# A change to a kernel

A Trainium2 kernel in raw Bass. Each change is traced through the code before it is run; then its result is given, and at the end why.

## The inputs

From the reference program:

~~~python
kernel_name = 'mk_seq_postln_d1_jaxref_r4_ab91af'
_drawn_inputs = setup_inputs
def setup_inputs(seed: int=0):
    np.random.seed(seed)
    _w = jnp.asarray
    def _L0_attn_setup():
        import jax, jax.numpy as jnp
        import numpy as np
        H, HKV, HD = (16, 4, 128)
        def _rope(x, cos, sin):
            xr = x.reshape(*x.shape[:-1], HD // 2, 2)
            a, b = (xr[..., 0], xr[..., 1])
            c = cos[None, :, None, :]
            s = sin[None, :, None, :]
            return jnp.stack([a * c - b * s, a * s + b * c], axis=-1).reshape(x.shape)
        key = jax.random.key(seed)
        ks = jax.random.split(key, 5)
        B, T, C = (2, 512, 512)
        std = 0.02
        return {'x': jax.random.normal(ks[0], (B, T, C), jnp.float32), 'Wq': jax.random.normal(ks[1], (C, H * HD), jnp.float32) * std, 'bq': jnp.zeros((H * HD,), jnp.float32), 'Wk': jax.random.normal(ks[2], (C, HKV * HD), jnp.float32) * std, 'bk': jnp.zeros((HKV * HD,), jnp.float32), 'Wv': jax.random.normal(ks[3], (C, HKV * HD), jnp.float32) * std, 'bv': jnp.zeros((HKV * HD,), jnp.float32), 'Wo': jax.random.normal(ks[4], (H * HD, C), jnp.float32) * std, 'bo': jnp.zeros((C,), jnp.float32)}
    _L0_attn_in = _L0_attn_setup()
    def _L0_ffn_setup():
        import jax, jax.numpy as jnp
        import numpy as np
        TOP_K = 8
        CAPACITY = 256
        key = jax.random.key(seed)
        k1, k2, k3, k4 = jax.random.split(key, 4)
        B, S, H, E, I = (2, 256, 512, 64, 192)
        hidden_states = jax.random.normal(k1, (B, S, H), dtype=jnp.float32)
        router_weight = jax.random.normal(k2, (E, H), dtype=jnp.float32) * 0.02
        gate_up_proj = jax.random.normal(k3, (E, H, 2 * I), dtype=jnp.float32) * 0.02
        down_proj = jax.random.normal(k4, (E, I, H), dtype=jnp.float32) * 0.02
        return {'hidden_states': hidden_states, 'router_weight': router_weight, 'gate_up_proj': gate_up_proj, 'down_proj': down_proj}
    _L0_ffn_in = _L0_ffn_setup()
    _d = {'L0_attn_x': _L0_attn_in['x'], 'L0_attn_Wq': _L0_attn_in['Wq'], 'L0_attn_bq': _L0_attn_in['bq'], 'L0_attn_Wk': _L0_attn_in['Wk'], 'L0_attn_bk': _L0_attn_in['bk'], 'L0_attn_Wv': _L0_attn_in['Wv'], 'L0_attn_bv': _L0_attn_in['bv'], 'L0_attn_Wo': _L0_attn_in['Wo'], 'L0_attn_bo': _L0_attn_in['bo'], 'L0_ffn_router_weight': _L0_ffn_in['router_weight'], 'L0_ffn_gate_up_proj': _L0_ffn_in['gate_up_proj'], 'L0_ffn_down_proj': _L0_ffn_in['down_proj']}
    _x0 = _d['L0_attn_x']
    _d['L0_attn_x'] = jax.random.normal(jax.random.fold_in(jax.random.key(seed), 1), (1, 2048, 512), dtype=_x0.dtype)
    del _x0
    return _d
def setup_inputs(seed=0):
    import zlib
    import numpy as np
    out = dict(_drawn_inputs(seed))
    spreads = {'L0_attn_bq': (0.0, 0.8),
     'L0_attn_bk': (0.0, 0.8),
     'L0_attn_bv': (0.0, 0.1),
     'L0_attn_bo': (0.0, 0.1)}
    factors = {'L0_attn_Wq': 3.572,
     'L0_attn_Wk': 3.514,
     'L0_ffn_router_weight': 5.471,
     'L0_ffn_gate_up_proj': 4.936,
     'L0_ffn_down_proj': 4.934}
    for name, (base, spread) in spreads.items():
        noise = np.random.default_rng([zlib.crc32(name.encode()), seed]).standard_normal(out[name].shape)
        drawn = base * np.exp(spread * noise) if base else spread * noise
        out[name] = jnp.asarray(drawn.astype(out[name].dtype))
    for name, factor in factors.items():
        out[name] = (out[name] * factor).astype(out[name].dtype)
    return out
~~~

## The kernel

This version passes the check below. Parts that the changes do not touch are left out, as marked.

~~~python
import itertools
from contextlib import ExitStack
from dataclasses import dataclass
from typing import Callable
import numpy as np
import concourse.bass as bass
from concourse import mybir
F32 = mybir.dt.float32
F32R = mybir.dt.float32r
BF16 = mybir.dt.bfloat16
F16 = mybir.dt.float16
I32 = mybir.dt.int32
# ... lines 13 to 15 left out
AX_X = mybir.AxisListType.X
P = 128
T = 2048
C = 512
H, HKV, HD = 16, 4, 128
G = H // HKV
E, TOPK, CAP = 64, 8, 256
I = 192
IT = I - P
NB = T // P
NC = C // P
# ... lines 27 to 29 left out
HI, LO = 0, 1
# ... lines 31 to 53 left out
class Place:
    def __init__(self, nc, prefix, base):
        self.nc, self.prefix, self.base, self.end = nc, prefix, base, 0
    def __call__(self, name, shape, dt=F32, kb=None):
        at = self.end if kb is None else int(kb * 1024)
# ... lines 59 to 63 left out
        self.end = at + -(-size // 32) * 32
        return self.nc.alloc_sbuf_tensor_at(self.prefix + name, shape, dt, offset=self.base + at)
def keep_busy(nc, n, bank, ident):
    for _ in range(n):
        nc.tensor.matmul(bank, ident, ident, start=True, stop=True)
def stage_project(nc, base, own, sems, passed, x, wqk, wv, bv, cos, sin, ident_d, mask_d, qk_d, v_d):
    NH = H + HKV
    with ExitStack() as ctx:
# ... lines 72 to 76 left out
        ident, maskf, identb, maskb = own.ident, own.maskf, own.identb, own.maskb
# ... lines 78 to 115 left out
        def sync(sp, preload):
            sp.dma_start(ident[:], ident_d).then_inc(ident_in, 16)
# ... lines 118 to 173 left out
        def tensor(pe):
            def transposes(tb, k, i, early):
# ... lines 176 to 178 left out
                for c in range(NC):
                    last = nc.tensor.transpose(pt[k][:, c, :], xraw[k][:, c * P:(c + 1) * P], ident[:])
# ... lines 181 to 205 left out
            keep_busy(nc, 7, pq[0][:, 0:P], rs[0][:, 0:P])
# ... lines 207 to 209 left out
            keep_busy(nc, 15, pq[0][:, 0:P], ident[:])
# ... lines 211 to 238 left out
        def scalar(act):
# ... lines 240 to 290 left out
            nc.scalar.copy(identb[:], ident[:]).then_inc(own.mask_ready, 1)
            act.wait_ge(own.mask_in, 16)
            nc.scalar.copy(maskb[:], maskf[:]).then_inc(own.mask_ready, 1)
# ... lines 294 to 339 left out
            def step(i, first):
                for k in range(2):
                    tb = i * 2 + k
                    x_lo(tb + 2, k)
                    v_bias(tb, k, first)
                    keep_lo(tb + 2, k)
                    v_lo_part(tb, k)
            step(0, True)
            with dve.Fori(1, NB // 2 - 1) as i:
                step(i, False)
            def weights_lo(n, k):
                dve.wait_ge(w_hi, n + 1)
                nc.vector.tensor_copy(bias_v[k][:], w_raw[k][:, NC * P:])
                nc.vector.tensor_tensor(w_s[k][LO][:], w_raw[k][:, 0:NC * P], w_s[k][HI][:].bitcast(F32), ALU.subtract
                                        ).then_inc(w_lo, 1)
            def rotate(q, n, head, t, first):
                k, cols = t % 2, slice(t * 512, (t + 1) * 512)
                if t == 0:
                    dve.wait_ge(w_lo, n + 1)
                dve.wait_ge(q_swap, q + 1)
                nc.vector.scalar_tensor_tensor(rc[k][:], pq[t][:], bias_v[head][:], cosT[:, cols], ALU.add, ALU.mult)
                nc.vector.tensor_tensor(rs[k][:], sw[k][:], sinT[:, cols], ALU.mult).then_inc(q_prod, 1)
            def join(q, t, first):
                k = t % 2
                if not first:
                    dve.wait_ge(q_hi, q - (NT - 1))
                wait_alone(dve, passed, q_prod, q + 1)
                nc.vector.tensor_tensor(qr[t][:], rc[k][:], rs[k][:], ALU.add).then_inc(q_rot, 1)
            def q_lo_part(q, k, t):
                dve.wait_ge(q_hi, q + 1)
                nc.vector.tensor_tensor(qout[k][:, t, LO, :], qr[t][:], qout[k][:, t, HI, :].bitcast(F32),
                                        ALU.subtract).then_inc(q_lo, 1)
            weights_lo(0, 0)
            for k in range(2):
                v_bias(NB - 2 + k, k, False)
                v_lo_part(NB - 2 + k, k)
            dve.wait_ge(const_in, 32)
            def head_step(i, first, last=False):
                for k in range(2):
                    n = i * 2 + k
                    for t in range(NT):
                        rotate(n * NT + t, n, k, t, first and k == 0)
                        if t >= 2:
                            q_lo_part(n * NT + (t - 2), k, t - 2)
                        elif k > 0:
                            q_lo_part(n * NT + (t - 2), 0, t + NT - 2)
                        elif not first:
                            q_lo_part(n * NT + (t - 2), 1, t + NT - 2)
                        join(n * NT + t, t, first and k == 0)
                        if t == 0 and not (last and k == 1):
                            weights_lo(n + 1, 1 - k)
            head_step(0, True)
            with dve.Fori(1, NH // 2 - 1) as i:
                head_step(i, False)
            head_step(NH // 2 - 1, False, last=True)
            for t in (NT - 2, NT - 1):
                q_lo_part(NH * NT - NT + t, 1, t)
        def gpsimd(pool):
            def keep_hi(i, first):
                for k in range(2):
                    wait_alone(pool, passed, xt_hi, i * 2 + (k + 1))
                    nc.gpsimd.tensor_copy(xT[HI][:, :, bass.ds((i * 2 + k) * P, P)], xt[k][HI][:].bitcast(F32)
                                          ).then_inc(hi_kept, 1)
            loop(pool, NB // 2, keep_hi)
    return Programs(sync, tensor, scalar, vector, gpsimd), stored
def stage_attend(nc, base, own, sems, passed, qk_d, v_d, o_d, wo, wo_raw, wo_in, wo_last, wo_last_in):
    U = NB * G
    ALL = HKV * U
    QUADS = ALL // G
    HEAD_QUADS = U // G
    blk = lambda u: u % U // G
    width = lambda u: (blk(u) + 1) * P
    ngrp = lambda u: 1 if width(u) <= 1024 else 2
    nblk = lambda f: f % HEAD_QUADS + 1
    npieces = lambda f: -(-nblk(f) // 4)
    SG = [0, *itertools.accumulate(ngrp(u) for u in range(ALL))]
    PG = [0, *itertools.accumulate(npieces(f) for f in range(QUADS))]
    PIECE = [(f, t) for f in range(QUADS) for t in range(npieces(f))]
    HEAD_GROUPS, HEAD_PIECES = SG[U], PG[HEAD_QUADS]
    KEEP = 8
# ... lines 420 to 432 stand in the diff
        f, k = divmod(i - TURN, G)
        n = npieces(f)
        return [(PG[f] + r // G, r % G) for r in range(k * n, (k + 1) * n)]
    def first_block(f, t):
        return t * nblk(f) // npieces(f)
    def in_piece(m):
        f, t = PIECE[m]
        return first_block(f, t + 1) - first_block(f, t)
    def out_step(f):
        return f * G + TURN + G + (3 // npieces(f + 1) if f + 1 < QUADS else 0)
    OUT = {out_step(f): f for f in range(QUADS)}
    LAST = out_step(QUADS - 1) + 1
    with ExitStack() as ctx:
        sb = Place(nc, "p2_", base)
        def ps(name, shape):
            return ctx.enter_context(nc.psum_tensor("p2_" + name, shape, F32))
        def sem(name):
            return sems.enter_context(nc.semaphore("p2_" + name))
        ident, maskf, identb, maskb = own.ident, own.maskf, own.identb, own.maskb
        kT = sb("kT", [P, NT, 2, 512], F32R, kb=3)
        v = sb("v", [P, NB, 2, HD], F32R)
        q = [sb(f"q{k}", [P, G, 2, 512], F32R, kb=(35, 167)[k]) for k in range(2)]
        prob = [sb(f"prob{k}", [P, T], kb=51 + 8 * k) for k in range(KEEP)]
        pT = [[sb(f"pT{k}{s}", [P, 4, G, P], F32R) for s in "hl"] for k in range(2)]
        oT = [sb(f"oT{k}", [P, G, 2, P], F32R) for k in range(2)]
        assert sb.end <= 159 * 1024
        k_next = sb("k_next", [P, 2, 512], F32R, kb=159)
        v_next = sb("v_next", [P, 4, 2, HD], F32R)
        assert sb.end == 167 * 1024
        sb.end = 2 * 1024 + 256
        nmax, nmax1 = sb("nmax", [P, KEEP]), sb("nmax1", [P, KEEP])
        nm = sb("nm", [P, KEEP])
        rsum = sb("rsum", [P, KEEP, 2])
        part = sb("part", [P, KEEP])
        den = sb("den", [P, KEEP])
# ... lines 468 to 473 stand in the diff
        next_in, k_first, v_first = sem("next_in"), sem("k_first"), sem("v_first")
        k_in = [None] + [sem(f"k_in{c}") for c in range(1, NT)]
        v_in = [None] + [sem(f"v_in{c}") for c in range(1, NT)]
        q_in = [sem(f"q_in{k}") for k in range(2)]
        scored, max_part, max_ready, exped = sem("scored"), sem("max_part"), sem("max_ready"), sem("exped")
        den_ready, inv_ready, normed = sem("den_ready"), sem("inv_ready"), sem("normed")
        turned, turn_hi, turn_lo = sem("turned"), sem("turn_hi"), sem("turn_lo")
        weighed, o_hi, o_lo = sem("weighed"), sem("o_hi"), sem("o_lo")
        o_out = [sem(f"o_out{k}") for k in range(2)]
        def load_q(sp, j, tc):
            sp.dma_start(q[tc % 2][:].bitcast(F32), qk_d[bass.ds(j * G + HKV, G), :, tc]
                         .rearrange("g p h t -> p g h t")).then_inc(q_in[tc % 2], 16)
        def load_next(sp, j):
            sp.dma_start(k_next[:].bitcast(F32), qk_d[bass.ds(j, 1), :, 0].rearrange("o p h t -> (o p) h t")
                         ).then_inc(next_in, 16)
            sp.dma_start(v_next[:].bitcast(F32), v_d[0:4, bass.ds(j, 1)].rearrange("b o p h d -> (o p) b h d")
                         ).then_inc(next_in, 16)
        def load_k(sp, j, c):
            sp.dma_start(kT[:, c].bitcast(F32), qk_d[bass.ds(j, 1), :, c].rearrange("o p h t -> (o p) h t")
                         ).then_inc(k_in[c], 16)
        def load_v(sp, j, c):
            sp.dma_start(v[:, c * 4:(c + 1) * 4, :, :].bitcast(F32), v_d[c * 4:(c + 1) * 4, bass.ds(j, 1)]
                         .rearrange("b o p h d -> (o p) b h d")).then_inc(v_in[c], 16)
        def first_k(sp):
            sp.dma_start(kT[:, 0].bitcast(F32), qk_d[0, :, 0]).then_inc(k_in0, 16)
        def first_v(sp):
            sp.dma_start(v[:, 0:4].bitcast(F32), v_d[0:4, 0].rearrange("b p h d -> p b h d")).then_inc(v_in0, 16)
        preload = (first_k, lambda sp: load_q(sp, 0, 0), first_v, lambda sp: load_k(sp, 0, 1),
                   lambda sp: load_v(sp, 0, 1), lambda sp: load_q(sp, 0, 1))
        def sync(sp, stored, first_blocks):
            def store(j, b):
                sp.wait_ge(o_lo, j * HEAD_QUADS + (b + 1 + FREE))
                sp.dma_start(o_d[b, :, bass.ds(j, 1)].rearrange("p o g h t -> p (o g) h t"),
                             oT[b % 2][:].bitcast(F32)).then_inc(o_out[b % 2], 16)
            def head(j, first=False, last=False):
                if first:
                    stored(sp)
                else:
                    sp.wait_ge(scored, j * HEAD_GROUPS)
                    load_k(sp, j, 1)
                    load_q(sp, j, 1)
                    store(j - 1, NB - 2)
                    store(j - 1, NB - 1)
                    sp.wait_ge(weighed, j * HEAD_PIECES + FREE)
                    load_v(sp, j, 1)
                for b in range(NB - 2):
                    store(j, b)
                    if b in (0, 4):
                        load_k(sp, j, 2 + b // 4)
                    if b in (2, 6):
                        load_v(sp, j, 2 + b // 4)
                    if b == 3:
                        if not first:
                            sp.wait_ge(k_first, j)
                            sp.wait_ge(v_first, j)
                        if not last:
                            load_next(sp, j + 1)
                        else:
                            sp.dma_start(wo_last[:], wo[:, WO_EARLY:, :]).then_inc(wo_last_in, 16)
                    if b in (1, 5, 9):
                        tc = b // 4
                        sp.wait_ge(scored, j * HEAD_GROUPS + SG[16 * tc + 16])
                        if tc < 2:
                            load_q(sp, j, tc + 2)
                        elif not last:
                            load_q(sp, j + 1, 0)
                        else:
                            for k in range(2):
                                sp.wait_ge(o_out[k], j * 8 * HEAD_QUADS + 16)
                            first_blocks[0](sp)
            head(0, first=True)
            with sp.Fori(1, HKV - 1) as j:
                head(j)
            sp.dma_start(wo_raw[:], wo[:, 0:WO_EARLY, :]).then_inc(wo_in, 16)
            head(HKV - 1, last=True)
            sp.wait_ge(turned, G * PG[QUADS - 1])
            first_blocks[1](sp)
            for b in (NB - 2, NB - 1):
                store(HKV - 1, b)
            for k in range(2):
                sp.wait_ge(o_out[k], 8 * QUADS)
        def tensor(pe):
            def scores(u, a):
                j, b, g, tc = u // U, blk(u), u % G, u % U // 16
                if u == 0:
                    pe.wait_ge(k_in0, 16)
                elif u % U == 0:
                    pe.wait_ge(k_first, j)
                elif u % 16 == 0 and a == 0:
                    pe.wait_ge(k_in[tc], j * 16 + 16)
                if a == 0 and u % 16 == 0:
                    pe.wait_ge(q_in[tc % 2], j * 32 + (16 + 16 * (tc // 2)))
# ... lines 566 to 580 stand in the diff
                u = f * G + g
                pe.wait_ge(normed, SG[u] + (first_block(f, t + 1) - 1) // 8 + 1)
                pe.wait_ge(turn_lo, m * G + g + 1)
                for n in range(in_piece(m)):
                    s = first_block(f, t) + n
                    mm = nc.tensor.transpose(TP[g % 2][:, n, :], prob[u % KEEP][:, s * P:(s + 1) * P], ident[:])
                mm.then_inc(turned, 1)
            def weigh(m, n):
                f, t = PIECE[m]
                s = first_block(f, t) + n
                if s == 0:
                    if f == 0:
                        pe.wait_ge(v_in0, 16)
                    elif f % HEAD_QUADS == 0:
                        pe.wait_ge(v_first, f // HEAD_QUADS)
                    pe.wait_ge(o_lo, f + 1)
                elif s % 4 == 0 and f % HEAD_QUADS == s:
                    pe.wait_ge(v_in[s // 4], f // HEAD_QUADS * 16 + 16)
                if n == 0:
                    pe.wait_ge(turn_lo, m * G + G + FREE)
                for i, (x, y) in enumerate(split3([v[:, s, h, :] for h in (HI, LO)],
                                                  [pT[m % 2][h][:, n, :, :] for h in (HI, LO)])):
                    mm = nc.tensor.matmul(O[f % 2][:], x, y, start=(s == 0 and i == 0),
                                          stop=(s == nblk(f) - 1 and i == 2))
                if n == in_piece(m) - 1:
                    mm.then_inc(weighed, 1)
            def weigh_behind(m, g):
# ... lines 608 to 616 stand in the diff
                if two[1] == 0:
                    weigh_behind(*one)
                turn(*two)
                scores(i, 1)
                if two[1] > 0:
# ... lines 622 to 642 stand in the diff
            for n in range(in_piece(len(PIECE) - 1)):
                weigh(len(PIECE) - 1, n)
            pe.wait_ge(exped, SG[ALL])
        def scalar(act, between):
            act.sem_inc(weighed, FREE)
            def exp(u, a):
                k = u % KEEP
                act.wait_ge(max_ready, SG[u] + a + 1)
                if a == 1:
# ... lines 652 to 658 stand in the diff
                if g == 0:
                    act.wait_ge(weighed, m + 1)
                n = in_piece(m)
                nc.scalar.copy(pT[m % 2][HI][:, 0:n, g, :], TP[g % 2][:, 0:n, :]).then_inc(turn_hi, 1)
            def out_hi(f):
                act.wait_ge(weighed, PG[f + 1] + FREE)
                if f >= 2:
                    act.wait_ge(o_out[f % 2], 16 * (f // 2))
# ... lines 667 to 677 stand in the diff
                step(i)
                if ALL < i <= ALL + len(between):
                    between[i - ALL - 1](act)
        def vector(dve, between):
            dve.sem_inc(turn_lo, FREE)
            dve.sem_inc(o_lo, FREE)
            def take_k(j):
                dve.wait_ge(next_in, j * 32)
                nc.vector.tensor_copy(kT[:, 0], k_next[:].bitcast(F32)).then_inc(k_first, 1)
            def take_v(j):
                dve.wait_ge(weighed, PG[j * HEAD_QUADS - 1] + 1 + FREE)
                nc.vector.tensor_copy(v[:, 0:4], v_next[:].bitcast(F32)).then_inc(v_first, 1)
            def wide_units(u):
                return SG[u + 1] - u - 1
            def row_max(u, a):
                k, wide = u % KEEP, ngrp(u) == 2
                dve.wait_ge(scored, SG[u] + a + 1)
# ... lines 695 to 704 stand in the diff
                    nc.vector.tensor_tensor(nm[:, k:k + 1], nmax[:, k:k + 1], nmax1[:, k:k + 1], ALU.min
                                            ).then_inc(max_ready, 1)
            def recip(u):
                k = u % KEEP
                dve.wait_ge(exped, SG[u + 1])
                if ngrp(u) == 1:
                    nc.vector.reciprocal(inv[:, k:k + 1], rsum[:, k, 0:1]).then_inc(inv_ready, 1)
                else:
                    nc.vector.scalar_tensor_tensor(den[:, k:k + 1], rsum[:, k, 0:1], part[:, k:k + 1], rsum[:, k, 1:2],
                                                   ALU.mult, ALU.add).then_inc(den_ready, 1)
                    dve.wait_ge(den_ready, wide_units(u))
                    nc.vector.reciprocal(inv[:, k:k + 1], den[:, k:k + 1]).then_inc(inv_ready, 1)
            def p_lo(m, g):
                dve.wait_ge(turn_hi, m * G + g + 1)
                n = in_piece(m)
                nc.vector.tensor_tensor(pT[m % 2][LO][:, 0:n, g, :], TP[g % 2][:, 0:n, :],
                                        pT[m % 2][HI][:, 0:n, g, :].bitcast(F32), ALU.subtract).then_inc(turn_lo, 1)
            def out_lo(f):
                dve.wait_ge(o_hi, f + 1)
                nc.vector.tensor_tensor(oT[f % 2][:, :, LO, :], O[f % 2][:], oT[f % 2][:, :, HI, :].bitcast(F32),
                                        ALU.subtract).then_inc(o_lo, 1)
            def step(i):
                if i % U == 0 and 0 < i < ALL:
                    take_k(i // U)
                if i % U == TURN - 1 and U < i < ALL:
                    take_v(i // U)
                todo = turns(i) if i < STEPS else []
                ahead = len(todo) == 4 and i < ALL and ngrp(i) == 1
                if ahead:
                    for m, g in todo[0:2]:
                        p_lo(m, g)
                if i < ALL:
                    row_max(i, 0)
                if 1 <= i <= ALL:
                    recip(i - 1)
                if not ahead:
                    for m, g in todo[0:2]:
                        p_lo(m, g)
                if i < ALL and ngrp(i) == 2:
                    row_max(i, 1)
                for m, g in todo[2:]:
                    p_lo(m, g)
                if i - 1 in OUT:
                    out_lo(OUT[i - 1])
            for i in range(LAST + 1):
                step(i)
                if ALL + 1 < i <= ALL + 1 + len(between):
                    between[i - ALL - 2](dve)
        def gpsimd(pool):
            def step(j, first):
                for u in range(U):
                    k = u % KEEP
                    wait_alone(pool, passed, inv_ready, j * U + (u + 1))
                    for a in range(ngrp(u)):
                        cols = slice(a * 1024, min(width(u), a * 1024 + 1024))
                        scale = part[:, k:k + 1] if a < ngrp(u) - 1 else 1.0
                        nc.gpsimd.tensor_scalar(prob[k][:, cols], prob[k][:, cols], inv[:, k:k + 1], scale,
                                                ALU.mult, ALU.mult).then_inc(normed, 1)
            loop(pool, HKV, step)
            pool.wait_ge(o_lo, QUADS + FREE)
    return Programs(sync, tensor, scalar, vector, gpsimd), preload
@dataclass
class Own:
    ident: object
    maskf: object
    identb: object
    maskb: object
    ident_in: object
    mask_in: object
    mask_ready: object
def stage_route(nc, base, own, sems, passed, x, wo, bo, rw, lower_d, o_d, x1_d, sum_d, wo_raw, wo_in, wo_last, wo_last_in):
    with ExitStack() as ctx:
        sb = Place(nc, "p3_", base)
        def ps(name, shape):
            return ctx.enter_context(nc.psum_tensor("p3_" + name, shape, F32))
        def sem(name):
            return sems.enter_context(nc.semaphore("p3_" + name))
        PARTS, EARLY = 4, 2
        FREE = 1
        ident, tokT = own.ident, own.tokT
# ... lines 785 to 807 left out
        x1 = [sb(f"x1{k}", [P, C]) for k in range(2)]
# ... lines 809 to 875 left out
        def sync(sp, load_weights, load_next):
# ... lines 877 to 888 left out
            def step(i, last=False, ahead=None):
                for k in range(2):
# ... lines 891 to 896 left out
                    sp.dma_start(x1_d[bass.ds(b * P, P), 0:C], x1[k][:]).then_inc(x1_out[k], 16)
                    sp.dma_start(sum_d[0][bass.ds(b * P, P), :], x1[k][:]).then_inc(sum_out[k], 16)
# ... lines 899 to 902 left out
                    if ahead is not None:
                        ahead(sp, b)
# ... lines 905 to 910 left out
            step(NB // 2 - 2, ahead=load_next)
            step(NB // 2 - 1, last=True, ahead=load_next)
        def tensor(pe):
            TABLE, TURN, ROUTE, SUM = 3, 6, 8, 14
            def project(b, k, heads, first):
                for n in heads:
                    if first and n % PART == 0:
                        pe.wait_ge(wo_lo, n // PART + 1)
                    for m, (a, w) in enumerate(split3([ot[k][:, n, s, :] for s in (HI, LO)],
                                                      [part(n)[:, 0, :] for part in (high, low)])):
                        mm = nc.tensor.matmul(acc[k][:], a, w, start=(n == 0 and m == 0), stop=(n == H - 1 and m == 2))
                if heads and heads[-1] == H - 1:
                    mm.then_inc(projected, 1)
            def turn(b, k, early):
                pe.wait_ge(normed, b + 1)
                if early:
                    pe.wait_ge(const_in, 48)
                    pe.wait_ge(ones_ready, 2)
                    pe.wait_ge(lower_ready, 1)
                if not early:
                    pe.wait_ge(copied, b)
                for c in range(NC):
                    mm = nc.tensor.transpose(xtp[:, c, :], x1[k][:, c * P:(c + 1) * P], ident[:])
                mm.then_inc(turned, 1)
            def logits(b, early):
# ... lines 936 to 938 left out
                for c in range(NC):
                    mm = nc.tensor.matmul(lg[:], x1T[:, c, :], rwT[:, c, :], start=(c == 0), stop=(c == NC - 1))
                mm.then_inc(routed, 1)
# ... lines 942 to 945 left out
            def table(b, last=False):
                pe.wait_ge(lo_ready, b + 1)
                pe.wait_ge(hi_ready, b + (FREE + 1))
                for n in range(TOPK):
                    mm = nc.tensor.matmul(tabs[:], lo_hot[:, n, :], hi_hot[:, n, :], start=False,
                                          stop=(last and n == TOPK - 1))
                mm.then_inc(tabled, 1)
            def step(i, first, tables):
                for k in range(2):
# ... lines 955 to 963 left out
                    if after:
                        turn(b - 1, 1 - k, first)
# ... lines 966 to 979 left out
            keep_busy(nc, 11, acc[0][:, 0:P], ident[:])
            turn(NB - 1, 1, False)
            table(NB - 3)
            logits(NB - 1, False)
            keep_busy(nc, 4, acc[0][:, 0:P], ident[:])
            sums(NB - 1)
            keep_busy(nc, 13, acc[0][:, 0:P], ident[:])
            table(NB - 2)
            keep_busy(nc, 6, acc[0][:, 0:P], ident[:])
            table(NB - 1, last=True)
            keep_busy(nc, 20, acc[0][:, 0:P], ident[:])
        def scalar(act, weights_hi):
# ... lines 992 to 1004 left out
            def exp(b):
                act.wait_ge(topped, b + 1)
                nc.scalar.activation(et[:], top[:], ACT.Exp, bias=ntop[:], accum_out=esum[:]).then_inc(exped, 1)
# ... lines 1008 to 1012 left out
            def step(i, first, last=False):
                for k in range(2):
# ... lines 1015 to 1019 left out
                    exp(b)
# ... lines 1021 to 1028 left out
            exp(NB - 2)
# ... lines 1030 to 1032 left out
            exp(NB - 1)
            mark(NB - 2, 0)
            mark(NB - 1, 1)
        def vector(dve, weights_lo, clear):
# ... lines 1037 to 1048 left out
            def chain(done, links, b):
                at = [0]
                def link(ins, between=None):
                    at[0] += 1
                    assert at[0] <= links
# ... lines 1054 to 1056 left out
                    wait_alone(dve, passed, done, b * links + at[0])
                return link
            def normalise(b, k, i, early):
# ... lines 1060 to 1070 left out
                nc.vector.tensor_scalar(x1[k][:], h[k][:], mv[:, 0:1], rstd[:], ALU.subtract, ALU.mult
# ... lines 1072 to 1097 left out
            def place(b, k, early, last=False):
# ... lines 1099 to 1107 left out
                link(nc.vector.tensor_reduce(pos[:], pick[:], AX_X, ALU.add), last_share if last else None)
# ... lines 1109 to 1193 left out
def stage_experts(nc, base, own, sems, passed, gu, dn, x1_d, sum_d):
    GU = 3 * P
    PARTS = 4
    ident, tokT = own.ident, own.tokT
    with ExitStack() as ctx:
# ... lines 1199 to 1227 left out
        py = [ps(f"py{c}", [P, C]) for c in range(CH)]
# ... lines 1229 to 1284 left out
        def tensor(pe):
            def turn(e):
                k = e % 2
                for c in range(CH):
                    pe.wait_ge(x_in[k][c], 16 * (e // 2 + 1))
                    if e >= 1:
                        pe.wait_ge(x_lo, (e - 1) * CH + c + 1)
                    for d in range(NC):
                        mm = nc.tensor.transpose(tp[c][:, d, :], xg[k][c][:, d * P:(d + 1) * P], ident[:])
                    mm.then_inc(turned, 1)
            def gate_up(e, fs=range(3)):
# ... lines 1296 to 1300 left out
                for f in fs:
                    out = (pgu[:, 0, :], pgu[:, 1, :], prest)[f]
                    for m, (a, b) in enumerate(split3(w_s[k], xT[k])):
                        for d in range(NC):
                            col = d * GU + f * P
                            mm = nc.tensor.matmul(out, a[:, col:col + P], b[:, d, :], start=(m == 0 and d == 0),
                                                  stop=(m == 2 and d == NC - 1))
                if fs[-1] == 2:
                    mm.then_inc(gated, 1)
            def down(e):
# ... lines 1311 to 1318 left out
                for c in range(CH):
# ... lines 1320 to 1323 left out
                    mm = nc.tensor.matmul(out, h_s[k][HI][:, 1, cols], t_x[k][:], start=False, stop=True)
                mm.then_inc(downed, 1)
            def pick_rows(b, k):
# ... lines 1327 to 1330 left out
                for c in range(CH):
                    for s in (LO, HI):
                        mm = nc.tensor.matmul(picked[b % len(picked)][:], pick[k][c][:, b * P:(b + 1) * P], y_s[k][c][s][:],
                                              start=(k == 0 and c == 0 and s == LO),
                                              stop=(k == LAST - 1 and c == CH - 1 and s == HI))
                if k == LAST - 1:
                    mm.then_inc(downed, 1)
            pe.wait_ge(table_ready, 1)
            turn(0)
            keep_busy(nc, 4, py[0][:, 0:P], ident[:])
            gate_up(0, range(1))
            turn(1)
            gate_up(0, range(1, 3))
            turn(2)
            for e in range(E):
                if e + 1 < E:
                    gate_up(e + 1)
                if 1 <= e < E - 2:
                    turn(e + 2)
                down(e)
            ahead = len(picked) - 1
            for b in range(ahead):
                pick_rows(b, 0)
            for b in range(NB):
                pick_rows(b, 1)
                if b + ahead < NB:
                    pick_rows(b + ahead, 0)
# ... lines 1358 to 1379 left out
        def scalar(act):
# ... lines 1381 to 1418 left out
            nc.scalar.activation(warm[:], ident[:, 0:1], ACT.Silu)
# ... lines 1420 to 1567 left out
class Shared:
    ident: object
# ... lines 1570 to 1576 left out
def whole(nc, base, passed, x, wqk, wv, bv, cos, sin, ident_d, mask_d, qk_d, v_d, o_d, wo, bo, rw, lower_d, x1_d, sum_d, gu,
          dn, out):
    with ExitStack() as sems:
# ... lines 1580 to 1582 left out
        tiles = [sb("ident", [P, P]), sb("maskf", [P, P]), sb("identb", [P, P], BF16), sb("maskb", [P, P], BF16)]
# ... lines 1584 to 1586 left out
        shared = Shared(own.ident, sb("tokT", [P, E, CH], U32, kb=TOKENS), sb("tokF", [P, LAST, CH]), sem("table_ready"), sem("spare_out"),
# ... lines 1588 to 1741 left out
def build(nc, x, wqk, wv, bv, cos, sin, ident, mask, lower, wo, bo, rw, gu, dn, out):
# ... lines 1743 to 1747 left out
    with ExitStack() as ctx:
        passed = ctx.enter_context(nc.semaphore("passed"))
        base = -(-nc.sbuf_base // 32) * 32
        whole(nc, base, passed, x, wqk, wv, bv, cos, sin, ident, mask, qk_d, v_d, o_d, wo, bo, rw, lower, x1_d, sum_d, gu, dn,
              out)
def constants():
# ... lines 1754 to 1762 left out
    return {"cos": cos, "sin": sin, "ident": np.eye(P, dtype=np.float32), "mask": mask, "lower": lower}
# ... lines 1764 to 1781 left out
_ORDER = ["x", "wqk", "wv", "bv", "cos", "sin", "ident", "mask", "lower", "wo", "bo", "rw", "gu", "dn"]
# ... lines 1783 to 1798 left out
~~~

## The check

Each version is built for the chip and then run in the instruction-level simulator with its race detector on. The run must end, and the outputs must be finite and agree with the reference within bounds. A version can fail by a data race, a semaphore race, a deadlock, NaN or inf, wrong values, a read of memory that it has not written, or a refusal by the build. The simulator fills memory that was never written with NaN and refuses most reads of bytes that still belong to an earlier tile.

## Change 1, to the kernel above

~~~diff
--- before.py
+++ after.py
@@ -420,13 +420,18 @@
     TURN = 5
     FREE = 2
     STEPS = ALL + TURN
-    def score_group(u, a):
-        return (u % 2) if ngrp(u) == 1 else a
+    def score_place(u, a):
+        if width(u) <= 512:
+            return u % 4 // 2, u % 2 * 512
+        return (u % 2 if ngrp(u) == 1 else a), 0
+    def score_banks(u, a):
+        s, c0 = score_place(u, a)
+        return range(2 * s + c0 // 512, 2 * s + -(-(c0 + min(width(u) - a * 1024, 1024)) // 512))
     before, last_use = {}, {}
     for u in range(ALL):
         for a in range(ngrp(u)):
-            before[(u, a)] = last_use.get(score_group(u, a))
-            last_use[score_group(u, a)] = SG[u] + a
+            before[(u, a)] = max((last_use[b] for b in score_banks(u, a) if b in last_use), default=None)
+            last_use.update((b, SG[u] + a) for b in score_banks(u, a))
     def turns(i):
         if i < TURN:
             return []
@@ -468,6 +473,9 @@
         inv = sb("inv", [P, KEEP])
         assert sb.end <= 3 * 1024
         S = ps("S", [P, 2, 1024])
+        def score_cols(u, a, x0, x1):
+            s, c0 = score_place(u, a)
+            return S[:, s, c0 + x0:c0 + x1]
         TP = [ps(f"TP{k}", [P, 4, P]) for k in range(2)]
         O = [ps(f"O{k}", [P, G, P]) for k in range(2)]
         k_in0, v_in0 = sem("k_in0"), sem("v_in0")
@@ -566,15 +574,14 @@
                 qs = [q[tc % 2][:, g, s, (b % 4) * P:(b % 4 + 1) * P] for s in (HI, LO)]
                 if before[(u, a)] is not None:
                     pe.wait_ge(exped, before[(u, a)] + 1)
-                s = score_group(u, a)
                 for c0 in range(a * 1024, min(width(u), a * 1024 + 1024), 512):
                     w = min(512, width(u) - c0)
-                    out = S[:, s, c0 - a * 1024:c0 - a * 1024 + w]
+                    out = score_cols(u, a, c0 - a * 1024, c0 - a * 1024 + w)
                     for n, (x, y) in enumerate(split3(qs, [kT[:, c0 // 512, s2, 0:w] for s2 in (HI, LO)])):
                         mm = nc.tensor.matmul(out, x, y, start=(n == 0), stop=(n == 2))
                     if c0 + w == width(u) and ngrp(u) == 1:
-                        mm = nc.tensor.matmul(S[:, s, width(u) - P - a * 1024:width(u) - a * 1024], identb[:],
-                                              maskb[:], start=False, stop=True, skip_group_check=True)
+                        mm = nc.tensor.matmul(score_cols(u, a, width(u) - P, width(u)), identb[:], maskb[:],
+                                              start=False, stop=True, skip_group_check=True)
                 mm.then_inc(scored, 1)
             def turn(m, g):
                 f, t = PIECE[m]
@@ -608,9 +615,11 @@
                 n = g - (G - in_piece(m - 1)) if m > 0 else -1
                 if n >= 0:
                     weigh(m - 1, n)
-            def turn_and_weigh(m, g):
-                turn(m, g)
-                weigh_behind(m, g)
+            def turn_and_weigh(*pair):
+                for m, g in pair:
+                    turn(m, g)
+                for m, g in pair:
+                    weigh_behind(m, g)
             def wide_step(i, one, two, *others):
                 scores(i, 0)
                 turn(*one)
@@ -622,21 +631,24 @@
                     weigh_behind(*one)
                 weigh_behind(*two)
                 for at in others:
-                    turn_and_weigh(*at)
+                    turn_and_weigh(at)
             def step(i):
                 todo = turns(i)
                 if i < ALL and ngrp(i) == 2:
                     wide_step(i, *todo)
                     return
-                ahead = 2 if len(todo) == 4 else 0
-                for at in todo[:ahead]:
-                    turn_and_weigh(*at)
+                pairs = len(todo) == 4
+                if pairs:
+                    turn_and_weigh(*todo[0:2])
                 if i < ALL:
                     scores(i, 0)
                 if i == 1:
-                    keep_busy(nc, 20, S[:, 0, 512:512 + P], ident[:])
-                for at in todo[ahead:]:
-                    turn_and_weigh(*at)
+                    keep_busy(nc, 20, TP[0][:, 0, :], ident[:])
+                if pairs:
+                    turn_and_weigh(*todo[2:4])
+                else:
+                    for at in todo:
+                        turn_and_weigh(at)
             pe.wait_ge(own.mask_ready, 2)
             for i in range(STEPS):
                 step(i)
@@ -652,7 +664,7 @@
                     nc.scalar.activation(part[:, k:k + 1], nmax[:, k:k + 1], ACT.Exp, scale=-1.0, bias=nm[:, k:k + 1])
                 w = min(1024, width(u) - a * 1024)
                 top = nm if a == ngrp(u) - 1 else nmax
-                nc.scalar.activation(prob[k][:, a * 1024:a * 1024 + w], S[:, score_group(u, a), 0:w], ACT.Exp,
+                nc.scalar.activation(prob[k][:, a * 1024:a * 1024 + w], score_cols(u, a, 0, w), ACT.Exp,
                                      bias=top[:, k:k + 1], accum_out=rsum[:, k, a:a + 1]).then_inc(exped, 1)
             def p_hi(m, g):
                 act.wait_ge(turned, m * G + g + 1)
@@ -667,11 +679,16 @@
                 nc.scalar.copy(oT[f % 2][:, :, HI, :], O[f % 2][:]).then_inc(o_hi, 1)
             def step(i):
                 todo = turns(i) if i < STEPS else []
-                for a in range(2):
-                    for m, g in todo[2 * a:2 * a + 2]:
+                if i < ALL and ngrp(i) == 1:
+                    for m, g in todo:
                         p_hi(m, g)
-                    if i < ALL and a < ngrp(i):
-                        exp(i, a)
+                    exp(i, 0)
+                else:
+                    for a in range(2):
+                        for m, g in todo[2 * a:2 * a + 2]:
+                            p_hi(m, g)
+                        if i < ALL:
+                            exp(i, a)
                 if i in OUT:
                     out_hi(OUT[i])
             for i in range(LAST):
@@ -695,10 +712,10 @@
                 w = min(1024, width(u) - a * 1024)
                 out = (nmax if a == 0 else nmax1) if wide else nm
                 if a == 1:
-                    diagonal = S[:, score_group(u, a), w - P:w]
+                    diagonal = score_cols(u, a, w - P, w)
                     nc.vector.tensor_tensor(diagonal, diagonal, maskf[:], ALU.add).then_inc(max_part, 1)
                     dve.wait_ge(max_part, 2 * wide_units(u) - 1)
-                r = nc.vector.reduce_max(out[:, k:k + 1], S[:, score_group(u, a), 0:w], AX_X, negate=True)
+                r = nc.vector.reduce_max(out[:, k:k + 1], score_cols(u, a, 0, w), AX_X, negate=True)
                 r.then_inc(max_part if a == 1 else max_ready, 1)
                 if a == 1:
                     dve.wait_ge(max_part, 2 * wide_units(u))
~~~

### Trace

1. Hunks, in order.
   - `score_group` becomes `score_place` and `score_banks`, and `before`/`last_use` are now kept per PSUM bank of S.
   - `score_cols` is added and slices S.
   - `scores` writes scores and mask through it.
   - `turn_and_weigh` takes several pairs and does all turns before the weighs.
   - The PE `step` handles four-entry steps as two pairs, and its `keep_busy` moves from S to `TP[0]`.
   - ACT `exp` reads `score_cols`.
   - ACT `step` runs every `p_hi` before `exp` in one-group steps.
   - `row_max` reads `score_cols`.

2. Places. S is `[P, 2, 1024]` F32, which is 8 KiB or four banks, numbered 0 to 3. TP takes two banks and O two, eight in all, unchanged. For u=0..3 (width 128), `u % 4 // 2, u % 2 * 512` gives (0,0), (0,512), (1,0), (1,512), so banks 0, 1, 2, 3. u=32, a=0 gives {0,1}; a=1 gives {2}, with width 1152-1024=128 touching only bank 2. That last set is `range(2,3)`, which is exact. No slice leaves its half of S.

3. Is a bank overwritten before its readers finish? PE waits `exped >= before + 1`, and `exp` runs on ACT in SG order, so the maximum over banks covers all of them.
   - u=4: bank 0, waits for exp(0).
   - u=16: banks 0,1, last u=12 and 13, waits for exp(13).
   - u=17: waits for exp(15).
   - u=18: waits for exp(16).
   - u=32, a=1: bank 2, last u=31.
   - u=33, a=1 (bank 2): waits for exp(32,1).
   - u=36, a=1 (width 1280-1024=256): again bank 2 only.
   - u=48, a=1 (width 1664) reaches bank 3, whose last user is u=31 and is long done.
   - u=64: waits for exp(63,0); u=66: waits for exp(63,1).

   The DVE read of each unit ends before its exp, since `act.wait_ge(max_ready, SG[u] + a + 1)` follows `reduce_max`. Closed.

4. Two engines in one bank? While ACT reads bank 0 for u=0, PE may write banks 1, 2, 3 and DVE may read bank 1. The Trainium skill's PSUM page makes bank × quadrant the unit of collision, and these differ. Four consecutive narrow units never share a bank because the offset is 512 floats, exactly one bank. Closed.

5. Accumulation bits. For u=1 the first product has `start=True` on bank 1 and clears that bank only. The mask matmul, with `start=False`, lands on columns 0..127 of the same chunk, all written just before, so it adds. For u=16, columns 512..639 lie in bank 1 and belong to the second chunk, also written with start. Bank 0's group is complete by then. Right.

6. Are SBUF slots still safe with scores further ahead? `nm[:, k]` has eight slots. `row_max(u)` waits for `scored(u)`, which follows exp(u-4) at least, so exp(u-8) is over. `rsum` and `inv` are protected through `max_ready` and `turned`, as step 8 shows for `prob`. PE stays in step order, so its lead is bounded by four units.

7. Pair order. Four-entry narrow steps below ALL are i=64j..64j+4, where i-5 lies in quads 14 and 15 of the previous head. n=4 there, so `todo` is piece m with g=0..3. `turn(m,0)` waits `turn_lo >= 4m+1` and `turn(m,1)` waits 4m+2. With FREE=2, the second means that all p_lo of piece m-1 are done. `weigh(m-1, 0)` waits `(m-1)*4+4+2 = 4m+2`, the same value. So in the first pair turning twice before weighing asks for nothing later. The transposes use TP[0] and TP[1], distinct banks, and each was freed by its own count. `p_hi(m,0)` waits `weighed >= m+1`, i.e. m-1 pieces, all finished by the earlier step. No cycle.

8. ACT order at i=64. ACT runs p_hi(m,0..3), then exp(64). p_hi(m,2) needs turn(m,2), which PE issues after `scores(64,0)` and after `turn_lo >= 4m+3`, that is p_lo(m,0). DVE has `ahead` true, so p_lo(m,0) and p_lo(m,1) come before `row_max(64)`. Then `recip(63)` needs exp(63), already done in ACT's step 63. `scores(64)` needs exp(63,0), also past. So p_hi(m,3) gets its turn, exp(64) follows, and DVE closes with p_lo(m,2) and p_lo(m,3). No wait points at exp(64) from the p_hi side.

   `prob` reuse: exp(4a) overwrites unit 4a-8, g=0 of quad a-2, whose last piece turns at step 4a. p_hi(m,0) before exp waits for that transpose, and the new order only strengthens it. With n=1 or 2 the order is unchanged, since `todo[0:2]` already came first; n=3 does not occur in narrow steps, because quads with nblk 9 to 12 fall in wide ones.

9. Wide and tail steps. For wide i the ACT `else` keeps p_hi two, exp(0), p_hi two, exp(1). At i≥ALL, `if i < ALL` skips exp, as before. PE at i=ALL runs both pairs without scores; DVE's `ahead` is false, and `recip(255)` waits for exp(255), issued earlier. `wide_step` passes each `at` as one tuple to `*pair`, giving one iteration. Good.

   `take_v` at i=68 wants the first piece of quad 15, weighed by step 66. `out_hi` and `out_lo` keep their steps.

10. `keep_busy` at i=1 writes `TP[0][:, 0, :]`, which is 128 columns. Old place bank 1 now holds u=1's live scores, so the move avoids overwriting them. The first real use of TP[0] is `turn` at i=5 on the same engine, and the skill's PSUM page says TensorE writes land in issue order. Nobody reads TP before that transpose, and ACT's reads wait on `turned`, DVE's on `turn_hi`, which follows them. No race inside this stage.

11. Stage boundary. TP's first transpose waited on `turn_lo`, which DVE's `sem_inc` grants on entering this stage; the new dummy writes do not. Bank 3 (u=3) is also written without an `exped` wait now, where earlier only banks 0, 1 and 2 were. Could stage_project's readers still hold these banks? Its PSUM allocation and the conditions for issuing the preloads are in left-out lines. Printed lines show `scores(0)` behind `k_in0`, `q_in` and `mask_ready`. No overlap is established, so this stays a residual risk.

12. Forecast. Bank tracking, pair order and ACT order all close with real counts. The riskiest new access is the early write of TP[0] and bank 3 at stage entry; within the stage it is closed by `turned` and the per-bank `exped` wait, while the handover cannot be settled from the printed lines. A pass is expected, with a data race at that handover as the alternative.

Verdict before the run: it passes the check (chance of passing: 75 in 100).

### Result

The version failed with a data race.

~~~text
PsumBankConflict: PSUM bank conflict (core 0): PE WRITE(p2_TP0) and the earlier Activation READ(p1_pq0) both use PSUM bank 4, partitions 0-31, and nothing orders them: the earlier instruction is Activation instruction #304 and engine PE is only synchronized with Activation instructions through #301.
Prior Instruction I-14880 : ACT Activation out=[dt.float32@p1_sw0_85_set+32768:[[512, 64], [1, 512]]] in=[dt.float32@p1_pq0_set:[[512, 64], [1, 512]], dt.float32@p1_bias1_58_set:[[1, 64], [1, 1]], 1, 0] func=ActivationFunctionType.Identity  update:S[p1_q_swap]++1
Current Instruction I-1941 :  PE Matmult out=[dt.float32@p2_TP0_set:[[512, 128], [1, 128]]] in=[dt.float32@p12_ident_49_set:[[128, 128], [1, 128]], dt.float32@p12_ident_49_set:[[128, 128], [1, 128]]] start_tensor_calc=True stop_tensor_calc=True tile_size=(128, 128) tile_position=(0, 0) 
~~~

## Trying a fix

The message sets the PE write of `p2_TP0` against stage_project's ACT read #304 of `p1_pq0`, both in PSUM bank 4; PE has synchronized with ACT only through #301. Its 128-column matmul from `ident` is the new `keep_busy(nc, 20, TP[0][:, 0, :], ident[:])` at i=1. `scores(0)` and `scores(1)` wait for inputs and the mask, and `before` is None for both, so nothing covers #304. The real first use, `turn` at i=5, waits for `normed`, which follows an `exp` later on ACT than #304. The dummy needs a bank free both of live scores and of stage_project's readers. Units 0 and 1 hold banks 0 and 1. Bank 3 is empty until `scores(3)`, which writes it without an `exped` wait anyway. Stage_project's use of bank 3 stands in left-out lines, but is likely over early.

~~~diff
--- before.py
+++ after.py
@@ -644,5 +644,5 @@
                     scores(i, 0)
                 if i == 1:
-                    keep_busy(nc, 20, TP[0][:, 0, :], ident[:])
+                    keep_busy(nc, 20, S[:, 1, 512:512 + P], ident[:])
                 if pairs:
                     turn_and_weigh(*todo[2:4])
~~~

TP[0] is left alone until its guarded transpose. The dummies stay inside bank 3; unit 3's product, later on PE with `start=True`, clears the bank's bits and overwrites columns 0 to 127 of that bank, and nobody reads it before `scored`. No count or space changes. The risk is a stage_project reader of bank 3 still unordered, which `scores(3)` would meet too, or a later fault of the pair order that the first hid. Both look less likely than a pass. Chance of passing: 86 in 100.

The patched version passed the check.

The run confirms that bank 3 is ordered where TP[0]'s bank was not; nothing was run on a chip. The patch cures the fault: the early write is gone from TP[0], no wait is added, and only the dummies' move off S is given up. That stage_project is done with bank 3 early was a guess at left-out lines; the pass supports its order, not its reason.

## Why change 1 failed

A dummy matmul is a real PSUM write, so it must follow every earlier reader of its bank, the previous stage's included. That rule is the bank × quadrant rule of the Trainium skill's PSUM page: two engines that overlap there raise an error and can return wrong data on a chip. The write could also destroy projections unread by ACT. Before the change the dummies used bank 1 of S, and TP's first write was `turn`, behind `turn_lo` and `normed`.

The trace in hindsight. Step 10 was too narrow. It cleared the moved `keep_busy` by looking only at later users: "Nobody reads TP before that transpose". The hazard was an earlier user of the same bank under another name.

Step 11 then reached the right place, saying that `turn_lo` guards the first transpose and that "the new dummy writes do not", but filed it as a residual risk. Step 12 kept `turned` rightly to the stage itself and left the handover open; what was wrong was to expect a pass all the same.

The printed code showed more: the credit on `turn_lo` is given by DVE on its entry, behind DVE's own waits on `q_swap`, so against the reported read both `turn_lo` and `normed`, which follows `exp(0)` on ACT, order the first `turn`. The dummies at `i == 1` come well before the first `turn` at i=5, and none of the waits printed for PE in this stage by then names `q_swap` or another late stage_project read.

Step 11's other suspect, bank 3 written early, also stands in the patched version: the dummies and then `scores(3, 0)` write it without an `exped` wait, and the simulator accepted both.

To carry over. When a dummy matmul is moved to another PSUM tile near a stage's start, check that something PE has already waited for follows the last access by another engine to that bank, also under the previous stage's name. `keep_busy` has no wait of its own, and the wait before the tile's first real write may come too late to cover it.
